# A change to a kernel

A Trainium2 kernel in raw Bass. Each change is traced through the code before it is run; then its result is given, and at the end why.

## The inputs

From the reference program:

~~~python
kernel_name = 'mk_recurrent_d1_jaxref_r8_c8ed87'
_drawn_inputs = setup_inputs
def setup_inputs(seed: int=0):
    np.random.seed(seed)
    _w = jnp.asarray
    def _L0_attn_setup():
        import jax, jax.numpy as jnp
        import numpy as np
        EMBED = 512
        H = 32
        KV = 8
        D = EMBED // H
        REP = H // KV
        def _rope(t, cos, sin):
            t = t.reshape(*t.shape[:-1], 2, D // 2)
            t1, t2 = (t[..., 0, :], t[..., 1, :])
            return jnp.concatenate([t1 * cos - t2 * sin, t1 * sin + t2 * cos], axis=-1)
        key = jax.random.key(seed)
        ks = jax.random.split(key, 7)
        B, S = (1, 256)
        x = jax.random.normal(ks[0], (B, S, EMBED), dtype=jnp.float32)
        wq = jax.random.normal(ks[1], (EMBED, EMBED), dtype=jnp.float32) * 0.02
        bq = jax.random.normal(ks[2], (EMBED,), dtype=jnp.float32) * 0.02
        wk = jax.random.normal(ks[3], (EMBED, KV * D), dtype=jnp.float32) * 0.02
        bk = jax.random.normal(ks[4], (KV * D,), dtype=jnp.float32) * 0.02
        wv = jax.random.normal(ks[5], (EMBED, KV * D), dtype=jnp.float32) * 0.02
        bv = jax.random.normal(ks[6], (KV * D,), dtype=jnp.float32) * 0.02
        return {'x': x, 'wq': wq, 'bq': bq, 'wk': wk, 'bk': bk, 'wv': wv, 'bv': bv}
    _L0_attn_in = _L0_attn_setup()
    def _L0_ffn_setup():
        import jax, jax.numpy as jnp
        import numpy as np
        C_CLAMP = 0.5
        EPS = 1e-06
        key = jax.random.key(seed)
        ks = jax.random.split(key, 6)
        B_, S, D, O, R, E = (4, 256, 512, 512, 16, 8)
        x = jax.random.normal(ks[0], (B_, S, D), dtype=jnp.float32)
        W = jax.random.normal(ks[1], (O, D), dtype=jnp.float32) * (1.0 / np.sqrt(D))
        b = jax.random.normal(ks[2], (O,), dtype=jnp.float32) * 0.01
        A = jax.random.normal(ks[3], (E, D, R), dtype=jnp.float32) * (1.0 / np.sqrt(D))
        Bm = jax.random.normal(ks[4], (E, R, O), dtype=jnp.float32) * (1.0 / np.sqrt(R))
        p_scores = jax.random.uniform(ks[5], (E,), dtype=jnp.float32)
        return {'x': x, 'W': W, 'b': b, 'A': A, 'B': Bm, 'p_scores': p_scores}
    _L0_ffn_in = _L0_ffn_setup()
    _d = {'L0_attn_x': _L0_attn_in['x'], 'L0_attn_wq': _L0_attn_in['wq'], 'L0_attn_bq': _L0_attn_in['bq'], 'L0_attn_wk': _L0_attn_in['wk'], 'L0_attn_bk': _L0_attn_in['bk'], 'L0_attn_wv': _L0_attn_in['wv'], 'L0_attn_bv': _L0_attn_in['bv'], 'L0_ffn_W': _L0_ffn_in['W'], 'L0_ffn_b': _L0_ffn_in['b'], 'L0_ffn_A': _L0_ffn_in['A'], 'L0_ffn_B': _L0_ffn_in['B'], 'L0_ffn_p_scores': _L0_ffn_in['p_scores']}
    _x0 = _d['L0_attn_x']
    _d['L0_attn_x'] = jax.random.normal(jax.random.fold_in(jax.random.key(seed), 1), (1, 1024, 512), dtype=_x0.dtype)
    del _x0
    return _d
def setup_inputs(seed=0):
    import zlib
    import numpy as np
    out = dict(_drawn_inputs(seed))
    spreads = {}
    factors = {'L0_attn_wq': 8.0,
     'L0_attn_bq': 8.0,
     'L0_attn_wk': 8.0,
     'L0_attn_bk': 8.0,
     'L0_attn_wv': 4.183,
     'L0_ffn_W': 2.852,
     'L0_ffn_b': 25.559,
     'L0_ffn_A': 5.79,
     'L0_ffn_B': 5.755,
     'L0_ffn_p_scores': 8.0,
     'L0_attn_bv': 4.493}
    for name, (base, spread) in spreads.items():
        noise = np.random.default_rng([zlib.crc32(name.encode()), seed]).standard_normal(out[name].shape)
        drawn = base * np.exp(spread * noise) if base else spread * noise
        out[name] = jnp.asarray(drawn.astype(out[name].dtype))
    for name, factor in factors.items():
        out[name] = (out[name] * factor).astype(out[name].dtype)
    return out
~~~

## The kernel

This version passes the check below.

~~~python
from contextlib import ExitStack
import numpy as np
import concourse.bass as bass
from concourse import mybir
from concourse.alu_op_type import AluOpType as ALU
F32 = mybir.dt.float32
BF16 = mybir.dt.bfloat16
ACT = mybir.ActivationFunctionType
AX = mybir.AxisListType
P = 128
S = 1024
E = 512
H, KV = 32, 8
D = E // H
REP = H // KV
NT = S // P
NE = E // P
HALF = S // 2
TH = NT // 2
CHUNKS = H // KV
RANK = 128
PARTS = 3
Q_SLOTS = (0, 1, 0, 1, 0, 2)
K_SLOTS = (0, 0, 1, 1, 2, 0)
KR = D * len(Q_SLOTS)
KM = KR + 2
VC = 32
PB = 4
ROW_ORDER = [j // 2 + (D // 2) * (j % 2) for j in range(D)]
PARTNER = [i ^ 8 for i in range(32)]
C_CLAMP, EPS_LN, EPS_M = 0.5, 1e-5, 1e-6
PJ = ([("xT", t, "act") for t in range(4)]
      + [("k", 0, "dve"), ("xT", 4, "act"), ("xT", 5, "act"), ("q", (0, 0), "dve"), ("xT", 6, "act"), ("xT", 7, "act"),
         ("k", 1, "dve"), ("q", (0, 1), "dve"), ("v", 0, "dve"), ("v", 1, "dve")])
MIXED = [("q", (1, 0), 0), ("q", (1, 1), 3), ("u", 0, 4), ("q", (2, 0), 3), ("u", 1, 4), ("q", (2, 1), 3), ("z", 0, 3),
         ("q", (3, 0), 2), ("z", 1, 3), ("q", (3, 1), 2), ("z", 2, 3), ("z", 3, 2)]
for _kind, _i, _rows in MIXED:
    if _kind == "z":
        PJ += [("m", _i, "act")]
    PJ += [(_kind, _i, "act" if _kind == "u" else "dve")]
    if (_kind, _i) == ("z", 1):
        PJ += [("max0", 0, "act")]
PJ_AT = {(kind, i): n for n, (kind, i, _) in enumerate(PJ)}
def emptied(n):
    who = PJ[n][2]
    return who, sum(w == who for _, _, w in PJ[:n + 1])
ST_PER, SM_PER = 66, 34
MAX1_SLOT, MAX0_SLOT = 4, 12
OUT1_SLOT, OUT0_SLOT = 2, 10
def st_score(g, s, h):
    return ST_PER * g + 4 * s + h + (s >= MAX1_SLOT) + (s >= MAX0_SLOT)
def st_max1(g):
    return ST_PER * g + 4 * MAX1_SLOT
def st_max0(g):
    return ST_PER * g + 4 * MAX0_SLOT + 1
def sm_base(g):
    return 31 + SM_PER * g
def sm_score(g, e, first=False):
    return sm_base(g) + e + (1 if e >= 2 * OUT1_SLOT else 0) + (1 if e >= 2 * OUT0_SLOT else 0) \
        + (1 if first and e < 2 * OUT1_SLOT else 0)
def sm_out1(g):
    return sm_base(g) + 2 * OUT1_SLOT
def sm_out0(g):
    return sm_base(g) + 2 * OUT0_SLOT + 1
LAST = KV - 1
SM_LAST = {what: sm_base(LAST) + i for i, what in enumerate((4, "out1", 5, 6, "out0", 7, "tail"))}
LATE_UNITS = {0: [(4, 0), (4, 1)], 1: [(4, 2), (4, 3), (4, NE)], 3: [(5, 0), (5, 1)], 4: [(5, 2), (5, 3)],
              5: [(5, NE), (6, 0)], 6: [(6, 1), (6, 2)], 7: [(6, 3), (6, NE)], 8: [(7, 0)], 9: [(7, 1)],
              11: [(7, 2)], 12: [(7, 3)], 13: [(7, NE)]}
def build(nc, x, wq, wk, wv, biases, bv, wT, b, A, B, p_sc, cosT, sinT, ident, identb, ones, out):
    ctx = ExitStack()
    with ctx:
        def sb(name, shape, dt=F32):
            return ctx.enter_context(nc.sbuf_tensor(name, shape, dt))
        def sem(name):
            return ctx.enter_context(nc.semaphore(name))
        x_sb = sb("x_sb", [P, NT, E])
        n_parts = 3 * PARTS * HALF // 2
        arena = sb("arena", [P, n_parts + 2 * HALF * 2 + NE * E + 2 * S])
        probs = arena[:, 0:PB * REP * HALF].rearrange("p (b h n) -> p b h n", b=PB, h=REP)
        def piece(start, *shape):
            letters = "abcd"[:len(shape)]
            return arena[:, start:start + int(np.prod(shape))].rearrange(
                f"p ({' '.join(letters)}) -> p {' '.join(letters)}", **dict(zip(letters, shape)))
        wq_sb = piece(0, NE, E)
        tables = piece(NE * E, 2, S)
        rot = piece(NE * E + 2 * S, 2, HALF)
        swp = piece(NE * E + 2 * S + 2 * HALF, 2, HALF)
        parts_at = NE * E + 2 * S + 4 * HALF
        parts = arena[:, parts_at:parts_at + n_parts].bitcast(BF16).rearrange(
            "p (b k n) -> p b k n", b=3, k=PARTS)
        cos_sb, sin_sb = tables[:, 0, :], tables[:, 1, :]
        xT_sb = sb("xT_sb", [P, 2 * NE * HALF])
        xT = xT_sb[:, :].rearrange("p (h c n) -> p h c n", h=2, c=NE)
        late_gate = xT_sb[:, 0:NE * HALF].rearrange("p (t n) -> p t n", t=TH)
        wT_sb = sb("wT_sb", [P, NE, E])
        xn = sb("xn", [P, 2, E])
        wkv = sb("wkv", [P, 2, NE, P])
        wk_sb, wv_sb = wkv[:, 0, :, :], wkv[:, 1, :, :]
        heads = wkv[:, :, :, :].rearrange("p a c n -> p a (c n)")
        gated = sb("gated", [P, TH, REP * D])
        A_sb = sb("A_sb", [P, NE, RANK])
        B_sb = sb("B_sb", [RANK, E])
        uT = sb("uT", [RANK, S])
        qA = sb("qA", [KM, 2, KV, REP, HALF], BF16)
        kA = sb("kA", [KM, KV, S], BF16)
        z_sb = sb("z_sb", [P, TH, E])
        late_heads = sb("late_heads", [P, TH, E])
        m_sb = sb("m_sb", [P, 3, E])
        junk = sb("junk", [P, 2, E], BF16)
        zeros = junk[:, 0, :]
        v_sb = sb("v_sb", [P, NT, KV * D])
        vg = sb("vg", [P, NT, VC])
        id_sb = sb("id_sb", [P, P])
        idb_sb = sb("idb_sb", [P, P], BF16)
        b_sb = sb("b_sb", [P, E])
        bv_sb = sb("bv_sb", [P, KV * D])
        bias = sb("bias", [P, CHUNKS + 1, 2])
        p_sb = sb("p_sb", [RANK, 1])
        stats = sb("stats", [P, NT, 6])
        mv = sb("mv", [P, NT, 2])
        rstd = sb("rstd", [P, NT])
        consts = sb("consts", [P, 4])
        norms = sb("norms", [P, NT, 2])
        gam = sb("gam", [P, NT, 2])
        negmax = sb("negmax", [P, 2, 16])
        maxp = sb("maxp", [P, 2, 32], BF16)
        maxT = sb("maxT", [32, 2, P], BF16)
        rsum = sb("rsum", [P, TH * REP])
        scaled = sb("scaled", [P, TH, REP * D])
        sm = ctx.enter_context(nc.psum_tensor("sm", [P, 2, S], F32))
        st = ctx.enter_context(nc.psum_tensor("st", [P, 3, HALF], F32))
        oT = ctx.enter_context(nc.psum_tensor("oT", [P, HALF], F32))
        def pj(n):
            return oT[:, :] if n % 4 == 3 else st[:, n % 4, :]
        x_in = [sem(f"x_in{t}") for t in range(NT)]
        wk_in, wq0_in, wq_in, wv_in, tab_in, ffn_in, small_in = (sem(n) for n in (
            "wk_in", "wq0_in", "wq_in", "wv_in", "tab_in", "ffn_in", "small_in"))
        id_in, ones_in = sem("id_in"), sem("ones_in")
        zeros_set = sem("zeros_set")
        const_set = sem("const_set")
        stats_done, mean_var, eps_added, rstd_done = (sem(n) for n in (
            "stats_done", "mean_var", "eps_added", "rstd_done"))
        xn_done = sem("xn_done")
        pj_full, pj_act, pj_dve = sem("pj_full"), sem("pj_act"), sem("pj_dve")
        cos_mul, swapped, sin_mul = sem("cos_mul"), sem("swapped"), sem("sin_mul")
        rotated, part1, left1, part2, part3 = (sem(n) for n in ("rotated", "part1", "left1", "part2", "part3"))
        stacked = [sem(f"stacked{n}") for n in range(2 + 2 * CHUNKS)]
        norm_done, pow_step, gamma_done = sem("norm_done"), sem("pow_step"), sem("gamma_done")
        gate_in, gate_tanh, gate_done = sem("gate_in"), sem("gate_tanh"), sem("gate_done")
        sm_full, sm_free = sem("sm_full"), sem("sm_free")
        st_full, st_free = sem("st_full"), sem("st_free")
        max_hi, max_parts, max_in = sem("max_hi"), sem("max_parts"), sem("max_in")
        v_ready, pv_done = sem("v_ready"), sem("pv_done")
        heads_out, sums_inv, heads_scaled, heads_gated, group_done = (sem(n) for n in (
            "heads_out", "sums_inv", "heads_scaled", "heads_gated", "group_done"))
        late_copied, late_scaled, late_added = sem("late_copied"), sem("late_scaled"), sem("late_added")
        stored = sem("stored")
        halves = [(kind, i) for kind, i, _ in PJ if kind in "kq"]
        def dense(t):
            return z_sb[:, t, :] if t < TH else late_gate[:, t - TH, :]
        LATE = (KV - 1) * REP * D
        block = ctx.enter_context(nc.Block())
        @block.sync
        def _(sp):
            for t in range(NT):
                sp.dma_start(x_sb[:, t, :], x[t * P:(t + 1) * P, :]).then_inc(x_in[t], 16)
            wq_v = wq.rearrange("(c p) n -> p c n", p=P)
            sp.dma_start(wv_sb, wv.rearrange("(c p) n -> p c n", p=P)).then_inc(wv_in, 16)
            sp.dma_start(wq_sb[:, :, P:E], wq_v[:, :, P:E]).then_inc(wq_in, 16)
            sp.dma_start(A_sb[:, :, :], A.rearrange("(c p) n -> p c n", p=P)).then_inc(ffn_in, 16)
            sp.dma_start(p_sb[:, :], p_sc).then_inc(ffn_in, 16)
            sp.dma_start(idb_sb[:, :], identb).then_inc(small_in, 16)
            sp.dma_start(kA[KR:KM, :, :], ones).then_inc(ones_in, 16)
            sp.dma_start(bv_sb[:, :], bv.partition_broadcast(P)).then_inc(wv_in, 16)
            sp.dma_start(wT_sb[:, :, :], wT.rearrange("(c p) n -> p c n", p=P)).then_inc(ffn_in, 16)
            sp.dma_start(B_sb[:, :], B).then_inc(ffn_in, 16)
            sp.dma_start(b_sb[:, :], b.partition_broadcast(P)).then_inc(ffn_in, 16)
            def maxima_row(g, half):
                sp.dma_start(qA[KR:KM, half, bass.ds(g, 1), :, :].rearrange("p a h (r c) -> p (a h r) c", c=P),
                             maxT[:, half, :]).then_inc(max_in, 16)
            for n, (kind, i) in enumerate(halves):
                if n == len(halves) - 1:
                    sp.wait_ge(pj_act, emptied(PJ_AT["max0", 0])[1])
                    maxima_row(0, 0)
                sp.wait_ge(part3, n + 1)
                for slot in range(len(Q_SLOTS)):
                    rows = slice(slot * D, (slot + 1) * D)
                    if kind == "k":
                        sp.dma_start(kA[rows, :, i * HALF:(i + 1) * HALF],
                                     parts[:, n % 3, K_SLOTS[slot], :]).then_inc(stacked[n], 16)
                    else:
                        c, hh = i
                        sp.dma_start(qA[rows, hh, 2 * c:2 * c + 2, :, :].rearrange("d a h n -> d (a h) n"),
                                     parts[:, n % 3, Q_SLOTS[slot], :]).then_inc(stacked[n], 16)
            def step(g, more):
                sp.wait_ge(st_free, st_max1(g) + 1)
                sp.wait_ge(max_in, 16 * (2 * g + 1))
                maxima_row(g, 1)
                if more:
                    sp.wait_ge(st_free, st_max0(g) + 1)
                    sp.wait_ge(max_in, 16 * (2 * g + 2))
                    maxima_row(g + 1, 0)
            step(0, True)
            with sp.Fori(1, LAST) as g:
                step(g, True)
            step(LAST, False)
            o_t = out.rearrange("(t p) n -> p t n", p=P)
            sp.wait_ge(group_done, KV - 1)
            sp.dma_start(o_t[:, 0:TH, 0:LATE], x_sb[:, 0:TH, 0:LATE]).then_inc(stored, 16)
            for t in range(TH, NT):
                if t == NT - 1:
                    sp.wait_ge(group_done, KV)
                    sp.dma_start(o_t[:, 0:TH, LATE:E], x_sb[:, 0:TH, LATE:E]).then_inc(stored, 16)
                sp.wait_ge(late_added, t - TH + 1)
                sp.dma_start(o_t[:, t, 0:LATE], x_sb[:, t, 0:LATE]).then_inc(stored, 16)
            sp.wait_ge(group_done, KV + 1)
            sp.dma_start(o_t[:, TH:NT, LATE:E], x_sb[:, TH:NT, LATE:E]).then_inc(stored, 16)
            sp.wait_ge(stored, 16 * (TH + 3))
        @block.gpsimd
        def _(pool):
            for n, v in enumerate((-0.5, 0.5, -1.0, 0.0)):
                pool.memset(consts[:, n:n + 1], v).then_inc(const_set, 1)
            pool.memset(vg[:, :, D + 1:VC], 0.0).then_inc(const_set, 1)
            pool.memset(vg[:, :, D:D + 1], 2.0).then_inc(const_set, 1)
            pool.wait_ge(const_set, 6)
            for t in range(NT):
                pool.wait_ge(mean_var, t + 1)
                pool.tensor_scalar(mv[:, t, 1:2], mv[:, t, 1:2], EPS_LN, None, ALU.add).then_inc(eps_added, 1)
                pool.wait_ge(eps_added, t + 1)
                pool.tensor_tensor(rstd[:, t:t + 1], mv[:, t, 1:2], consts[:, 0:1], ALU.pow).then_inc(rstd_done, 1)
            def rope_sum(n):
                pool.wait_ge(sin_mul, n + 1)
                pool.tensor_tensor(rot[:, n % 2, :], rot[:, n % 2, :], swp[:, n % 2, :], ALU.add).then_inc(rotated, 1)
            def left_over(n):
                pool.wait_ge(part1, n + 1)
                pool.tensor_tensor(rot[:, n % 2, :], rot[:, n % 2, :], parts[:, n % 3, 0, :],
                                   ALU.subtract).then_inc(left1, 1)
            def third_part(n):
                pool.wait_ge(part2, n + 1)
                pool.tensor_tensor(parts[:, n % 3, 2, :], rot[:, n % 2, :], parts[:, n % 3, 1, :],
                                   ALU.subtract).then_inc(part3, 1)
            rope_sum(0)
            for n in range(len(halves) - 2):
                left_over(n)
                if n < len(halves) - 3:
                    rope_sum(n + 1)
                third_part(n)
            def split(n):
                rope_sum(n)
                left_over(n)
                third_part(n)
            def gamma(t):
                pool.wait_ge(norm_done, 2 * t + 2)
                pool.tensor_tensor(gam[:, t, :], norms[:, t, :], consts[:, 1:2].broadcast_to((P, 2)),
                                   ALU.pow).then_inc(pow_step, 1)
                pool.wait_ge(pow_step, 4 * t + 1)
                pool.tensor_scalar(gam[:, t, 1:2], gam[:, t, 1:2], EPS_M, None, ALU.add).then_inc(pow_step, 1)
                pool.wait_ge(pow_step, 4 * t + 2)
                pool.tensor_tensor(gam[:, t, 1:2], gam[:, t, 1:2], consts[:, 2:3], ALU.pow).then_inc(pow_step, 1)
                pool.wait_ge(pow_step, 4 * t + 3)
                pool.tensor_tensor(gam[:, t, 0:1], gam[:, t, 0:1], gam[:, t, 1:2], ALU.mult).then_inc(pow_step, 1)
                pool.wait_ge(pow_step, 4 * t + 4)
                pool.tensor_scalar(gam[:, t, 0:1], gam[:, t, 0:1], C_CLAMP, 1.0, ALU.mult,
                                   ALU.min).then_inc(gamma_done, 1)
            def maxima(half, count, filled, emptied_by):
                pool.wait_ge(sm_free, filled)
                if emptied_by is not None:
                    pool.wait_ge(*emptied_by)
                pool.tensor_tensor(maxp[:, half, 0:16], negmax[:, half, :], consts[:, 3:4].broadcast_to((P, 16)),
                                   ALU.add).then_inc(max_hi, 1)
                pool.wait_ge(max_hi, count)
                pool.tensor_tensor(maxp[:, half, 16:32], negmax[:, half, :], maxp[:, half, 0:16],
                                   ALU.subtract).then_inc(max_parts, 1)
            def group_values(g):
                cols = bass.ds(g * D, D)
                pool.tensor_tensor(vg[:, :, 0:D], v_sb[:, :, cols],
                                   bv_sb[:, cols].unsqueeze(1).broadcast_to((P, NT, D)), ALU.add).then_inc(v_ready, 1)
            maxima(0, 1, 16, None)
            gamma(0)
            split(len(halves) - 2)
            gamma(1)
            split(len(halves) - 1)
            pool.wait_ge(pj_dve, emptied(PJ_AT["v", 1])[1])
            pool.wait_ge(wv_in, 32)
            group_values(0)
            gamma(2)
            gamma(3)
            maxima(1, 2, 32, None)
            def finish(g, half, n, gate_at):
                pool.wait_ge(heads_scaled, 2 * g + half + 1)
                cols = bass.ds(g * (REP * D), REP * D)
                ts = slice(half * TH, (half + 1) * TH)
                pool.tensor_tensor(gated[:, :, :], scaled[:, :, :], gate_at[:, :, cols],
                                   ALU.mult).then_inc(heads_gated, 1)
                pool.wait_ge(heads_gated, n + 1)
                pool.tensor_tensor(x_sb[:, ts, cols], x_sb[:, ts, cols], gated[:, :, :],
                                   ALU.add).then_inc(group_done, 1)
            def step(g, first=False):
                if not first:
                    pool.wait_ge(pv_done, 16 * g)
                    group_values(g)
                maxima(0, 2 * g + 3, sm_score(g, 15) + 1,
                       (pj_full, PJ_AT["max0", 0] + 1) if first else (st_full, st_max0(g - 1) + 1))
                if first:
                    pool.wait_ge(gate_done, TH)
                finish(g, 0, g, z_sb)
                maxima(1, 2 * g + 4, sm_score(g, 31) + 1, (st_full, st_max1(g) + 1))
            step(0, first=True)
            with pool.Fori(1, LAST) as g:
                step(g)
            def add_late(t):
                pool.wait_ge(gate_done, t + 1)
                held = late_heads[:, t - TH, 0:LATE]
                pool.tensor_tensor(held, held, late_gate[:, t - TH, 0:LATE], ALU.mult).then_inc(late_scaled, 1)
                pool.wait_ge(late_scaled, t - TH + 1)
                pool.tensor_tensor(x_sb[:, t, 0:LATE], x_sb[:, t, 0:LATE], held, ALU.add).then_inc(late_added, 1)
            pool.wait_ge(pv_done, 16 * LAST)
            group_values(LAST)
            gamma(4)
            gamma(5)
            add_late(4)
            gamma(6)
            add_late(5)
            finish(LAST, 0, LAST, z_sb)
            add_late(6)
            gamma(7)
            add_late(7)
            finish(LAST, 1, LAST + 1, late_gate)
        @block.scalar
        def _(act):
            act.dma_start(id_sb[:, :], ident).then_inc(id_in, 16)
            act.dma_start(wk_sb, wk.rearrange("(c p) n -> p c n", p=P)).then_inc(wk_in, 16)
            act.dma_start(wq_sb[:, :, 0:P], wq.rearrange("(c p) n -> p c n", p=P)[:, :, 0:P]).then_inc(wq0_in, 16)
            act.dma_start(bias[:, :, :], biases).then_inc(small_in, 16)
            act.dma_start(cos_sb, cosT).then_inc(tab_in, 16)
            act.dma_start(sin_sb, sinT).then_inc(tab_in, 16)
            for t in range(NT):
                act.wait_ge(pj_full, PJ_AT["xT", t] + 1)
                act.activation(xT[:, t // TH, :, t % TH * P:(t % TH + 1) * P],
                               pj(PJ_AT["xT", t]).rearrange("p (c n) -> p c n", c=NE), ACT.Copy).then_inc(pj_act, 1)
            def cast(n):
                act.wait_ge(rotated, n + 1)
                if n >= 3:
                    act.wait_ge(stacked[n - 3], 16 * len(Q_SLOTS))
                act.activation(parts[:, n % 3, 0, :], rot[:, n % 2, :], ACT.Copy).then_inc(part1, 1)
                act.wait_ge(left1, n + 1)
                act.activation(parts[:, n % 3, 1, :], rot[:, n % 2, :], ACT.Copy).then_inc(part2, 1)
            for n in range(len(halves) - 2):
                cast(n)
                if n in (5, 6):
                    hh = n - 5
                    e = PJ_AT["u", hh]
                    act.wait_ge(ffn_in, 80)
                    act.wait_ge(pj_full, e + 1)
                    act.activation(uT[:, hh * HALF:(hh + 1) * HALF], pj(e), ACT.Copy,
                                   scale=p_sb[:, 0:1]).then_inc(pj_act, 1)
            def gate_tanh_of(t):
                act.wait_ge(gate_in, t + 1)
                act.activation(m_sb[:, t % 3, :], dense(t), ACT.Tanh, scale=0.5).then_inc(gate_tanh, 1)
            def squares(t):
                n = PJ_AT["m", t]
                act.wait_ge(pj_full, n + 1)
                if t >= 3:
                    act.wait_ge(gate_done, t - 2)
                if t >= 1:
                    act.wait_ge(norm_done, 2 * t)
                act.activation(junk[:, 1, :], pj(n), ACT.Square,
                               accum_out=norms[:, t, 1:2]).then_inc(norm_done, 1)
                act.activation(m_sb[:, t % 3, :], pj(n), ACT.Copy).then_inc(pj_act, 1)
                act.wait_ge(pj_dve, emptied(PJ_AT["z", t])[1])
                act.activation(junk[:, 0, :], z_sb[:, t, :], ACT.Square,
                               accum_out=norms[:, t, 0:1]).then_inc(norm_done, 1)
            squares(0)
            gate_tanh_of(0)
            cast(len(halves) - 2)
            squares(1)
            act.wait_ge(pj_full, PJ_AT["max0", 0] + 1)
            act.activation(maxT[:, 0, :], pj(PJ_AT["max0", 0]).bitcast(BF16)[0:32, 0:P], ACT.Copy).then_inc(pj_act, 1)
            gate_tanh_of(1)
            cast(len(halves) - 1)
            squares(2)
            squares(3)
            gate_tanh_of(2)
            def evacuate(g, half, n, free):
                act.wait_ge(pv_done, 16 * g + 8 * (half + 1))
                if free is not None:
                    act.wait_ge(sm_full, free)
                act.activation(heads[:, half, :], oT[:, :], ACT.Copy).then_inc(heads_out, 1)
            def step(g, first=False, last=False):
                for s in range(16):
                    if s == MAX1_SLOT:
                        act.wait_ge(st_full, st_max1(g) + 1)
                        if not first:
                            act.wait_ge(max_in, 16 * 2 * g)
                        act.activation(maxT[:, 1, :], st[:, st_max1(0) % 3, :].bitcast(BF16)[0:32, 0:P],
                                       ACT.Copy).then_inc(st_free, 1)
                    if s == MAX0_SLOT and last:
                        pass
                    elif s == MAX0_SLOT:
                        act.wait_ge(st_full, st_max0(g) + 1)
                        act.wait_ge(max_in, 16 * (2 * g + 1))
                        act.activation(maxT[:, 0, :], st[:, st_max0(0) % 3, :].bitcast(BF16)[0:32, 0:P],
                                       ACT.Copy).then_inc(st_free, 1)
                    for h in range(REP):
                        late = 1 if last and s >= MAX0_SLOT else 0
                        act.wait_ge(st_full, st_score(g, s, h) + 1 - late)
                        if h == 0 and not (first and s < PB):
                            act.wait_ge(pv_done, 16 * g + s - PB + 1)
                        if first and h == 0 and s in (1, 2):
                            act.wait_ge(part3, len(halves))
                        if first and h == 0 and s == 3:
                            act.wait_ge(stacked[len(halves) - 1], 16 * len(Q_SLOTS))
                        act.activation(probs[:, s % PB, h, :], st[:, (st_score(0, s, h) - late) % 3, :], ACT.Exp,
                                       scale=float(D) ** -0.5).then_inc(st_free, 1)
                        if first and (s, h) == (3, 3):
                            gate_tanh_of(3)
                        if last and (s, h) in ((3, 3), (7, 3), (10, 3), (15, 3)):
                            gate_tanh_of({3: 4, 7: 5, 10: 6, 15: 7}[s])
                        if s == 0 and h == 2 and not first:
                            evacuate(g - 1, 1, 2 * g - 1, sm_base(g - 1) + 2 * OUT1_SLOT + 1)
                        if s == 8 and h == 2:
                            evacuate(g, 0, 2 * g, None if first else sm_out0(g - 1) + 1)
            step(0, first=True)
            with act.Fori(1, LAST) as g:
                step(g)
            step(LAST, last=True)
            evacuate(LAST, 1, 2 * LAST + 1, SM_LAST["out1"] + 1)
        @block.vector
        def _(dve):
            def normalise(t):
                dve.wait_ge(rstd_done, t + 1)
                if t >= 2:
                    dve.wait_ge(pj_full, PJ_AT["xT", t - 2] + 1)
                dve.tensor_scalar(xn[:, t % 2, :], x_sb[:, t, :], mv[:, t, 0:1], rstd[:, t:t + 1],
                                  ALU.subtract, ALU.mult).then_inc(xn_done, 1)
            dve.memset(zeros, 0.0).then_inc(zeros_set, 1)
            for t in range(NT):
                dve.wait_ge(x_in[t], 16)
                dve.bn_stats(stats[:, t, :], x_sb[:, t, :]).then_inc(stats_done, 1)
                dve.wait_ge(stats_done, t + 1)
                dve.bn_aggr(mv[:, t, :], stats[:, t, :]).then_inc(mean_var, 1)
                if t >= 1:
                    normalise(t - 1)
            normalise(NT - 1)
            def rope(kind, i):
                n = halves.index((kind, i))
                col = CHUNKS if kind == "k" else i[0]
                hh = i if kind == "k" else i[1]
                e = PJ_AT[kind, i]
                tok = slice(hh * HALF, (hh + 1) * HALF)
                dve.wait_ge(pj_full, e + 1)
                if n >= 2:
                    dve.wait_ge(part3, n - 1)
                dve.scalar_tensor_tensor(rot[:, n % 2, :], pj(e), bias[:, col, 0:1], cos_sb[:, tok],
                                         ALU.add, ALU.mult).then_inc(cos_mul, 1)
                dve.stream_shuffle(swp[:, n % 2, :], pj(e), PARTNER).then_inc(pj_dve, 1)
                dve.wait_ge(pj_dve, emptied(e)[1])
                dve.scalar_tensor_tensor(swp[:, n % 2, :], swp[:, n % 2, :], bias[:, col, 1:2], sin_sb[:, tok],
                                         ALU.add, ALU.mult).then_inc(sin_mul, 1)
            dve.wait_ge(small_in, 32)
            dve.wait_ge(tab_in, 32)
            for kind, i in halves[:4]:
                rope(kind, i)
            for hh in range(2):
                e = PJ_AT["v", hh]
                dve.wait_ge(pj_full, e + 1)
                dve.tensor_copy(v_sb[:, hh * TH:(hh + 1) * TH, :],
                                pj(e).rearrange("p (t n) -> p t n", t=TH)).then_inc(pj_dve, 1)
            def row_max(n_full, bank, half, r, parts_done):
                dve.wait_ge(sm_full, n_full)
                if parts_done is not None:
                    dve.wait_ge(max_parts, parts_done)
                dve.tensor_reduce(negmax[:, half, r:r + 1], sm[:, bank, :], AX.X, ALU.max,
                                  negate=True).then_inc(sm_free, 1)
            def gate_sum(t):
                dve.wait_ge(gamma_done, t + 1)
                if t < TH:
                    dve.wait_ge(pj_act, emptied(PJ_AT["m", t])[1])
                dve.scalar_tensor_tensor(dense(t), m_sb[:, t % 3, :], gam[:, t, 0:1], dense(t),
                                         ALU.mult, ALU.add).then_inc(gate_in, 1)
            def gate(t):
                dve.wait_ge(gate_tanh, t + 1)
                dve.scalar_tensor_tensor(dense(t), m_sb[:, t % 3, :], 1.0, dense(t),
                                         ALU.add, ALU.mult).then_inc(gate_done, 1)
            gate_work = {("q", (3, 0), 1): (gate_sum, 0), ("z", 1, 0): (gate, 0),
                         ("q", (3, 1), 1): (gate_sum, 1), ("z", 2, 0): (gate, 1),
                         ("z", 3, 1): (gate_sum, 2)}
            n = 0
            for kind, i, rows in MIXED:
                if (kind, i) == ("z", 0):
                    dve.wait_ge(ffn_in, 80)
                for r in range(rows):
                    row_max(n + 1, n % 2, n // 16, n % 16, None)
                    n += 1
                    if (kind, i, r) in gate_work:
                        stage, t = gate_work[kind, i, r]
                        stage(t)
                if kind == "q":
                    rope("q", i)
                if kind == "z":
                    e = PJ_AT["z", i]
                    dve.wait_ge(pj_full, e + 1)
                    dve.tensor_tensor(z_sb[:, i, :], pj(e), b_sb[:, :], ALU.add).then_inc(pj_dve, 1)
            def scale_heads(n_full, bank, n, to, done):
                turned = sm[:, bank, 0:HALF].rearrange("p (t h c) -> p t h c", t=TH, h=REP)
                dve.wait_ge(sm_full, n_full)
                if done is not None:
                    dve.wait_ge(group_done, done)
                dve.reciprocal(rsum[:, :].rearrange("p (t h) -> p t h", t=TH), turned[:, :, :, D]).then_inc(sums_inv, 1)
                dve.wait_ge(sums_inv, n + 1)
                dve.tensor_tensor(to.rearrange("p t (h d) -> p t h d", h=REP), turned[:, :, :, 0:D],
                                  rsum[:, :].rearrange("p (t h) -> p t h", t=TH).unsqueeze(3)
                                  .broadcast_to((P, TH, REP, D)), ALU.mult).then_inc(heads_scaled, 1)
                dve.wait_ge(heads_scaled, n + 1)
                dve.sem_inc(sm_free, 1)
            def hold_heads(g, n_full, bank):
                scale_heads(n_full, bank, 2 * g + 1, late_heads[:, :, bass.ds(g * (REP * D), REP * D)], None)
            def step(g, first=False):
                for e in range(32):
                    if e == 2 * OUT1_SLOT and not first:
                        hold_heads(g - 1, sm_out1(g) + 1, sm_out1(0) % 2)
                    if e == 2 * OUT0_SLOT:
                        scale_heads(sm_out0(g) + 1, sm_out0(0) % 2, 2 * g, scaled[:, :, :], None if first else g)
                    row_max(sm_score(g, e, first) + 1, sm_score(0, e, first) % 2, e // 16, e % 16,
                            2 * g + e // 16 + 1 if e % 16 == 0 else None)
                    if first and e == 2:
                        gate_sum(3)
                    if first and e == 4:
                        gate(2)
                    if first and e == 9:
                        gate(3)
            step(0, first=True)
            with dve.Fori(1, LAST) as g:
                step(g)
            def late_dense(t):
                n = SM_LAST[t]
                unread = uT[:, 0:HALF]
                dve.wait_ge(sm_full, n + 1)
                dve.tensor_tensor(dense(t), sm[:, n % 2, 0:HALF], b_sb[:, :], ALU.add).then_inc(late_copied, 1)
                dve.wait_ge(gate_done, t - 2)
                dve.tensor_copy(m_sb[:, t % 3, :], sm[:, n % 2, HALF:S]).then_inc(late_copied, 1)
                dve.wait_ge(late_copied, 2 * (t - TH) + 2)
                dve.sem_inc(sm_free, 1)
                for k, values in ((1, m_sb[:, t % 3, :]), (0, dense(t))):
                    dve.wait_ge(norm_done, 2 * t + 1 - k)
                    dve.scalar_tensor_tensor(unread, values, 1.0, values, ALU.mult, ALU.mult,
                                             accum_out=norms[:, t, k:k + 1]).then_inc(norm_done, 1)
            late_dense(4)
            hold_heads(LAST - 1, SM_LAST["out1"] + 1, SM_LAST["out1"] % 2)
            gate_sum(4)
            late_dense(5)
            gate(4)
            gate_sum(5)
            late_dense(6)
            gate(5)
            gate_sum(6)
            scale_heads(SM_LAST["out0"] + 1, SM_LAST["out0"] % 2, 2 * LAST, scaled[:, :, :], LAST)
            gate(6)
            late_dense(7)
            gate_sum(7)
            gate(7)
            scale_heads(SM_LAST["tail"] + 1, SM_LAST["tail"] % 2, 2 * LAST + 1, scaled[:, :, :], LAST + 1)
        @block.tensor
        def _(pe):
            def claim(n):
                if n >= 4:
                    who, count = emptied(n - 4)
                    pe.wait_ge(pj_act if who == "act" else pj_dve, count)
            def project(kind, i, weight, columns, moving, rows=0):
                n = PJ_AT[kind, i]
                claim(n)
                for c in range(NE):
                    mm = pe.matmul(pj(n), weight[:, c, columns], moving[:, c, :], start=(c == 0), stop=(c == NE - 1))
                    if c == NE - 1:
                        mm.then_inc(pj_full, 1)
                    if c < rows:
                        next_maximum()
            def turn_tokens(t):
                n = PJ_AT["xT", t]
                pe.wait_ge(xn_done, t + 1)
                claim(n)
                for c in range(NE):
                    mm = pe.transpose(pj(n)[:, c * P:(c + 1) * P], xn[:, t % 2, c * P:(c + 1) * P], id_sb[:, :])
                mm.then_inc(pj_full, 1)
            def keep_warm(count):
                for _ in range(count):
                    pe.matmul(sm[:, 0, 0:HALF], zeros[:, 0:P], zeros[:, :], start=True, stop=True)
            pe.wait_ge(zeros_set, 1)
            keep_warm(13)
            pe.wait_ge(id_in, 16)
            for kind, i, _ in PJ[:PJ_AT["v", 0]]:
                if kind == "xT":
                    turn_tokens(i)
                    keep_warm(2 if i < TH else 0)
                elif kind == "k":
                    pe.wait_ge(wk_in, 16)
                    pe.wait_ge(pj_act, TH * (i + 1))
                    project("k", i, wk_sb, slice(0, P), xT[:, i])
                else:
                    pe.wait_ge(wq0_in, 16)
                    project("q", i, wq_sb, slice(0, P), xT[:, i[1]])
            pe.wait_ge(wv_in, 32)
            for hh in range(2):
                n = PJ_AT["v", hh]
                claim(n)
                for t in range(TH):
                    for c in range(NE):
                        mm = pe.matmul(pj(n)[:, t * P:(t + 1) * P], xT[:, hh, c, t * P:(t + 1) * P], wv_sb[:, c, :],
                                       start=(c == 0), stop=(c == NE - 1))
                mm.then_inc(pj_full, 1)
            pe.wait_ge(wq_in, 16)
            def score_rows(g, e, n, bank, freed):
                half, h, qt = e // 16, (e % 16) // TH, e % TH
                if freed is not None:
                    pe.wait_ge(sm_free, freed)
                for kh in range(2):
                    mm = pe.matmul(sm[:, bank, kh * HALF:(kh + 1) * HALF],
                                   qA[0:KR, half, bass.ds(g, 1), h, qt * P:(qt + 1) * P]
                                   .rearrange("p a n -> p (a n)"),
                                   kA[0:KR, bass.ds(g, 1), kh * HALF:(kh + 1) * HALF].rearrange("p a n -> p (a n)"),
                                   start=True, stop=True)
                mm.then_inc(sm_full, 1)
            entries = iter(range(32))
            def next_maximum():
                e = next(entries)
                for n in {0: (0, 1, 2), 16: (3,)}.get(e, ()):
                    pe.wait_ge(stacked[n], 16 * len(Q_SLOTS))
                score_rows(0, e, e, e % 2, e - 1 if e >= 2 else None)
            def turn_maxima(out_bank, half):
                return pe.transpose(out_bank.bitcast(BF16)[0:32, 0:P], maxp[:, half, :], idb_sb[:, :])
            for kind, i, rows in MIXED:
                if kind == "q":
                    c, hh = i
                    project("q", i, wq_sb, slice(c * P, (c + 1) * P), xT[:, hh], rows)
                if (kind, i) == ("u", 0):
                    pe.wait_ge(ffn_in, 80)
                if kind == "u":
                    project("u", i, A_sb, slice(0, RANK), xT[:, i], rows)
                if kind == "z":
                    dense_tile = xT[:, i // TH, :, i % TH * P:(i % TH + 1) * P]
                    n = PJ_AT["m", i]
                    claim(n)
                    pe.wait_ge(pj_act, emptied(PJ_AT["u", i // TH])[1])
                    pe.matmul(pj(n), uT[:, i * P:(i + 1) * P], B_sb[:, :], start=True, stop=True).then_inc(pj_full, 1)
                    project("z", i, dense_tile, slice(0, P), wT_sb, rows)
                if (kind, i) == ("z", 1):
                    pe.wait_ge(small_in, 32)
                    n = PJ_AT["max0", 0]
                    claim(n)
                    pe.wait_ge(max_parts, 1)
                    turn_maxima(pj(n), 0).then_inc(pj_full, 1)
            pe.wait_ge(const_set, 6)
            pe.wait_ge(ones_in, 16)
            def claim_bank(bank):
                claim(4 + max(n for n in range(len(PJ)) if n % 4 == bank))
            for n in range(4, len(halves) - 2):
                pe.wait_ge(stacked[n], 16 * len(Q_SLOTS))
            def values(g, s, exps, free):
                kt = s % NT
                pe.wait_ge(st_free, exps)
                if kt == 0:
                    if free is None and s == 0:
                        claim_bank(3)
                    if free is not None:
                        pe.wait_ge(heads_out, free)
                    if s == 0:
                        pe.wait_ge(v_ready, g + 1)
                for h in range(REP):
                    mm = pe.matmul(oT[h * VC:(h + 1) * VC, :], vg[:, kt, :], probs[:, s % PB, h, :],
                                   start=(kt == 0), stop=(kt == NT - 1))
                mm.then_inc(pv_done, 1)
            def turn_heads(half, bank, n_heads, freed):
                pe.wait_ge(heads_out, n_heads)
                pe.wait_ge(sm_free, freed)
                for t in range(TH):
                    mm = pe.transpose(sm[:, bank, t * P:(t + 1) * P], heads[:, half, t * P:(t + 1) * P], id_sb[:, :])
                mm.then_inc(sm_full, 1)
            def late_unit(t, c):
                n = SM_LAST[t]
                if c == 0:
                    pe.wait_ge(sm_free, n - 1)
                if c < NE:
                    pe.matmul(sm[:, n % 2, 0:HALF], xT[:, 1, c, (t - TH) * P:(t - TH + 1) * P], wT_sb[:, c, :],
                              start=(c == 0), stop=(c == NE - 1))
                else:
                    pe.matmul(sm[:, n % 2, HALF:S], uT[:, t * P:(t + 1) * P], B_sb[:, :],
                              start=True, stop=True).then_inc(sm_full, 1)
            def step(g, first=False, last=False):
                for s in range(16):
                    half, kt = s // NT, s % NT
                    fewer = 1 if last and s >= MAX0_SLOT else 0
                    def score_cols(h):
                        n = st_score(g, s, h) - fewer
                        if first and s == 0 and h < 3:
                            claim_bank(h)
                        else:
                            pe.wait_ge(st_free, n - 2)
                        pe.matmul(st[:, (st_score(0, s, h) - fewer) % 3, :],
                                  kA[:, bass.ds(g, 1), kt * P:(kt + 1) * P].rearrange("p a n -> p (a n)"),
                                  qA[:, half, bass.ds(g, 1), h, :].rearrange("p a n -> p (a n)"),
                                  start=True, stop=True).then_inc(st_full, 1)
                    def next_rows(e):
                        if not last:
                            n = sm_score(g, e, first)
                            score_rows(g + 1, e, n, sm_score(0, e, first) % 2, n - 1)
                    if s == MAX1_SLOT:
                        pe.wait_ge(max_parts, 2 * g + 2)
                        pe.wait_ge(st_free, st_max1(g) - 2)
                        turn_maxima(st[:, st_max1(0) % 3, :], 1).then_inc(st_full, 1)
                    if s == MAX0_SLOT and not last:
                        pe.wait_ge(max_parts, 2 * g + 3)
                        pe.wait_ge(st_free, st_max0(g) - 2)
                        turn_maxima(st[:, st_max0(0) % 3, :], 0).then_inc(st_full, 1)
                    if s % NT == 0:
                        pe.wait_ge(max_in, 16 * (2 * g + half + 1))
                    score_cols(0)
                    if s == OUT1_SLOT and not first:
                        n = SM_LAST["out1"] if last else sm_out1(g)
                        turn_heads(1, (n if last else sm_out1(0)) % 2, 2 * g, n - 1)
                    if s == OUT0_SLOT:
                        n = SM_LAST["out0"] if last else sm_out0(g)
                        turn_heads(0, (n if last else sm_out0(0)) % 2, 2 * g + 1, n - 1)
                    if last:
                        units = list(LATE_UNITS.get(s, ()))
                    next_rows(2 * s)
                    if last and units:
                        late_unit(*units.pop(0))
                    score_cols(1)
                    if s > 0:
                        values(g, s - 1, st_score(g, s - 1, 3) + 1 - (1 if last and s - 1 >= MAX0_SLOT else 0),
                               None if first and s == 1 else 2 * g + (s - 1) // NT)
                    elif not first:
                        values(g - 1, 15, st_score(g - 1, 15, 3) + 1, None)
                    if last and units:
                        late_unit(*units.pop(0))
                    score_cols(2)
                    next_rows(2 * s + 1)
                    if last and units:
                        late_unit(*units.pop(0))
                    score_cols(3)
            step(0, first=True)
            for n in range(len(halves) - 2, len(halves)):
                pe.wait_ge(stacked[n], 16 * len(Q_SLOTS))
            with pe.Fori(1, LAST) as g:
                step(g)
            step(LAST, last=True)
            values(LAST, 15, st_score(LAST, 15, 3), None)
            turn_heads(1, SM_LAST["tail"] % 2, 2 * LAST + 2, SM_LAST["tail"] - 1)
def kernel(L0_attn_x, L0_attn_wq, L0_attn_bq, L0_attn_wk, L0_attn_bk, L0_attn_wv, L0_attn_bv,
           L0_ffn_W, L0_ffn_b, L0_ffn_A, L0_ffn_B, L0_ffn_p_scores):
    import concourse.bacc as bacc
    from concourse.bass_utils import run_bass_kernel_spmd
    def rows(a):
        a = np.asarray(a)
        a = a.reshape(*a.shape[:-1], -1, KV, D)[..., ROW_ORDER]
        return np.moveaxis(a, -1, -2).reshape(*a.shape[:-3], -1)
    def columns(a):
        own = a.reshape(-1, D, KV)
        partner = own.reshape(-1, D // 2, 2, KV)[:, :, ::-1].reshape(own.shape)
        return np.stack([own, partner], -1).reshape(-1, P, 2)
    inv_freq = np.float32(1.0) / np.float32(10000.0) ** (np.arange(0, D, 2, dtype=np.float32) / np.float32(D))
    ang = np.arange(S, dtype=np.float32)[:, None] * inv_freq[None, :]
    sign = np.array([-1.0 if d < D // 2 else 1.0 for d in ROW_ORDER], np.float32)
    pair = [d % (D // 2) for d in ROW_ORDER]
    cosT = np.repeat(np.cos(ang).T[pair], KV, axis=0)
    sinT = np.repeat(np.sin(ang).T[pair] * sign[:, None], KV, axis=0)
    f = {
        "x": np.asarray(L0_attn_x).reshape(S, E),
        "wq": rows(L0_attn_wq),
        "wk": rows(L0_attn_wk),
        "wv": np.asarray(L0_attn_wv),
        "biases": np.concatenate([columns(rows(L0_attn_bq)), columns(rows(L0_attn_bk))]).transpose(1, 0, 2),
        "bv": np.asarray(L0_attn_bv),
        "wT": np.asarray(L0_ffn_W).T,
        "b": np.asarray(L0_ffn_b),
        "A": np.asarray(L0_ffn_A).transpose(1, 0, 2).reshape(E, RANK),
        "B": np.asarray(L0_ffn_B).reshape(RANK, E),
        "p_sc": np.repeat(np.asarray(L0_ffn_p_scores), RANK // len(L0_ffn_p_scores))[:, None],
        "cosT": cosT.astype(np.float32),
        "sinT": sinT.astype(np.float32),
        "ident": np.eye(P, dtype=np.float32),
        "ones": np.ones((KM - KR, KV, S), np.float32).astype(mybir.dt.np(BF16)),
        "identb": np.eye(P, dtype=np.float32).astype(mybir.dt.np(BF16)),
    }
    nc = bacc.Bacc("TRN2", target_bir_lowering=False, num_devices=1)
    arrays = {f"in_{k}": np.ascontiguousarray(v) for k, v in f.items()}
    args = {k: nc.dram_tensor(f"in_{k}", v.shape, mybir.dt.from_np(v.dtype), kind="ExternalInput").ap()
            for k, v in ((k, arrays[f"in_{k}"]) for k in f)}
    out = nc.dram_tensor("out", (S, E), F32, kind="ExternalOutput").ap()
    build(nc, out=out, **args)
    r = run_bass_kernel_spmd(nc, [arrays], core_ids=[0])
    return r.results[0]["out"].reshape(1, S, E)
~~~

## The check

Each version is built for the chip and then run in the instruction-level simulator with its race detector on. The run must end, and the outputs must be finite and agree with the reference within bounds. A version can fail by a data race, a semaphore race, a deadlock, NaN or inf, wrong values, a read of memory that it has not written, or a refusal by the build. The simulator fills memory that was never written with NaN and refuses most reads of bytes that still belong to an earlier tile.

## Change 1, to the kernel above

~~~diff
--- before.py
+++ after.py
@@ -45,8 +45,8 @@
     who = PJ[n][2]
     return who, sum(w == who for _, _, w in PJ[:n + 1])
 ST_PER, SM_PER = 66, 34
-MAX1_SLOT, MAX0_SLOT = 4, 12
-OUT1_SLOT, OUT0_SLOT = 2, 10
+MAX1_SLOT, MAX0_SLOT = 3, 11
+OUT1_SLOT, OUT0_SLOT = 5, 13
 def st_score(g, s, h):
     return ST_PER * g + 4 * s + h + (s >= MAX1_SLOT) + (s >= MAX0_SLOT)
 def st_max1(g):
~~~

### Trace

1. Single hunk. `MAX1_SLOT, MAX0_SLOT` go from 4, 12 to 3, 11: they place the two maxima transposes in the three-bank `st` ring, through `st_score`, `st_max1`, `st_max0`, and touch `st_full`, `st_free`, `maxT`, `max_parts`, `max_in`. `OUT1_SLOT, OUT0_SLOT` go from 2, 10 to 5, 13: they place the two head transposes in the `sm` ring, through `sm_score`, `sm_out1`, `sm_out0`, and touch `sm_full`, `sm_free`, `heads`, `heads_out`.

2. Numbering of the `st` ring. At g=0, (2,3) is 11, `st_max1` is 12, and (3,0) is 12+1=13. (10,3) is 44, `st_max0` is 45, (11,0) is 46. The ring is gap free; 66 per group is a multiple of 3, so banks stay fixed. PE, ACT and the counts all use these functions.

3. Numbering of the `sm` ring. In the first step e=0 is 31+0+1=32, e=9 is 41, e=10 is 31+10+1=42, e=25 is 57, `sm_out0(0)` is 31+27=58, and e=26 is 59. In a middle step e=9 is base+9, out1 base+10, e=10 base+11. DVE runs its out blocks at e == 2*OUT, and PE turns heads at s == OUT before row 2*s, so both orders agree.

4. Does an earlier maximum starve in step 0? PE at s=3 needs `max_parts` 2, from `maxima(1, 2, 32, None)`, whose rows all come from the MIXED phase. At s=11 it needs 3, from `maxima(0, 3, ...)` on row 15, which PE issues at s=7. Pool does that before `finish(0, 0, ...)`, which waits for the heads turned at s=13. These waits run forward.

5. Does a middle step reuse `heads` too soon? `evacuate(g - 1, 1, ...)` waits for `sm_base(g - 1) + 2 * OUT1_SLOT + 1`, that is the previous turn of half 1 has completed; half 0 waits for `sm_out0(g - 1) + 1`. Both follow the moved constants. PE at s=5 needs `heads_out` 2g, given by ACT at (0,2), and at s=13 needs 2g+1, given at (8,2). That is ordered.

6. Last step, `sm` order. SM_LAST is fixed: 4, out1, 5, 6, out0, 7, tail. `(5,0)` starts at s=3, before out1 at s=5, but only `(5, NE)` increments `sm_full`, and at s=5 the turn comes before the units. Similarly out0 at s=13 precedes `(7, NE)`. Unit `(5,0)` waits for base+1, the freeing of tile 4, whose bank it takes. The increments therefore keep the SM_LAST order.

7. Who else depends on out1 in the last step? DVE runs `late_dense(4)`, `hold_heads(LAST - 1, SM_LAST["out1"] + 1, ...)`, then `gate_sum(4)`. `gate_sum(4)` is the fifth `gate_in` increment, since tiles 0..3 gave four. So `gate_in` 5 needs out1 turned by PE, at s=5 after `score_cols(0)`.

8. ACT in the last step calls `gate_tanh_of(4)` after the exp of (3,3): `act.wait_ge(gate_in, t + 1)`, value 5. Can PE reach s=5 with ACT held there? Let k be the `st` index of (3,3), 462+12+3+1=478. When that exp completes, `st_free` reaches k+1=479. PE's rule is `pe.wait_ge(st_free, n - 2)`: (4,0) is 479 and needs 477; (4,1) is 480, needs 478; (4,2) is 481, needs 479. (4,3) is 482 and needs 480, which is the exp of (4,0). ACT runs that only after `gate_tanh_of(4)`.

9. Does anything else raise `st_free`? Only ACT does, from the exps and the maxima copies. The max1 copy at s=3 is already counted as index 474, and max0 is skipped when last. PE therefore stops at (4,3), DVE stops in `hold_heads` on `sm_full`, and ACT stops on `gate_in`: ACT needs DVE, DVE needs PE, PE needs ACT. With the old slot 2, PE reached out1 before ACT's wait; at 5 it cannot.

10. Could a failure come first? Moved accesses keep their guards: `maxima_row` still waits for `st_free` of the copy, the copy waits for the previous `max_in`, and score rows read only 0:KR, apart from the maxima rows being written. No earlier unordered access appears. The closed cycle in group 7 is independent of timing, so the forecast is a hang after groups 0..6 complete.

Verdict before the run: it deadlocks (chance of passing: 3 in 100).

### Result

The version deadlocked.

~~~text
DeadlockException: Deadlock detected!
simulate(): machine quiescent with 24 timeline(s) still parked — deadlock:
  core 0 I-1164: parked on SemWait { wait: SyncWait { sync_type: semaphore, id: 148, ant_name: Some("gate_in"), wait_mode: sem_ge_imm, wait_value: Some(5), wait_reg: None }, receive_overhead_ns: 8 }
  core 0 I-1756: parked on SemWait { wait: SyncWait { sync_type: semaphore, id: 151, ant_name: Some("sm_full"), wait_mode: sem_ge_imm, wait_value: Some(271), wait_reg: None }, receive_overhead_ns: 7 }
  core 0 I-201: parked on SemWait { wait: SyncWait { sync_type: semaphore, id: 167, ant_name: Some("late_added"), wait_mode: sem_ge_imm, wait_value: Some(1), wait_reg: None }, receive_overhead_ns: 0 }
  core 0 I-3388: parked on SemWait { wait: SyncWait { sync_type: semaphore, id: 154, ant_name: Some("st_free"), wait_mode: sem_ge_imm, wait_value: Some(480), wait_reg: None }, receive_overhead_ns: 29 }
  core 0 I-458: parked on SemWait { wait: SyncWait { sync_type: semaphore, id: 145, ant_name: Some("norm_done"), wait_mode: sem_ge_imm, wait_value: Some(12), wait_reg: None }, receive_overhead_ns: 35 }
[cut]
~~~

## Trying a fix

Steps 7 to 9 found this cycle: ACT waits for `gate_in` 5, DVE for `sm_full` 271, which is 269+1+1 for out1, and PE for `st_free` 480. ACT's wait has to follow (4,3), so that PE passes the turn at slot 5; the new slots stay.

~~~diff
--- before.py
+++ after.py
@@ -416,6 +416,6 @@
                         if first and (s, h) == (3, 3):
                             gate_tanh_of(3)
-                        if last and (s, h) in ((3, 3), (7, 3), (10, 3), (15, 3)):
-                            gate_tanh_of({3: 4, 7: 5, 10: 6, 15: 7}[s])
+                        if last and (s, h) in ((4, 3), (7, 3), (10, 3), (15, 3)):
+                            gate_tanh_of({4: 4, 7: 5, 10: 6, 15: 7}[s])
                         if s == 0 and h == 2 and not first:
                             evacuate(g - 1, 1, 2 * g - 1, sm_base(g - 1) + 2 * OUT1_SLOT + 1)
~~~

With (4,3) done, PE can issue up to (5,2), past the out1 turn and `(5, NE)`, so `hold_heads` and `gate_sum(4)` finish. The later tanh calls need tile 5 from slot 5, tile 6 from slot 7, and out0 with tile 7 from slot 13, before their waits at slots 7, 10 and 15. The remaining risk is a hidden race in the last group, but its buffers keep their counted guards. Chance of passing: 92 in 100.

The patched version passed the check.

The run confirms that one moved call cures the cycle and that slots 3, 11, 5 and 13 work with it; the patched version was not run on a chip. The try's "has to follow (4,3)" is too strong: (5,0), number 483, needs `st_free` 481, so following (4,1) would already let the turn go. The patch gives up the earlier place of tile 4's tanh, four exps sooner; By the same count `OUT1_SLOT` = 4 would also let PE turn the heads, after (4,0), while ACT is held. Neither of these two alternatives was run.

## Why change 1 failed

The deciding rule is that a consumer may block inside an in-order stream only where the producer can still reach the instruction that releases it. It comes from the code's waits: `pe.wait_ge(st_free, n - 2)` limits how far scores run ahead. The turn at slot 2 lay before the held exp and protected the kernel. A chip would hang too: the Trainium skill's hang-debugging page names unsatisfiable semaphore waits as a cause. No chip run is shown.

The trace in hindsight. The forecast was right. Steps 7 to 9 decided it and hold. The numbering in steps 2 and 3 holds on a recount. The result settles the question of step 10: nothing stopped the run before the hang in the last step. The end of step 10 says too much, though, with "after groups 0..6 complete": the out1 turn that PE never reaches carries the second half of group 6's heads, so `hold_heads(LAST - 1, ...)` is stuck and group 6 is not complete. It is the steps 0 to 6 of the group loop that PE and ACT have finished. The patched version passed with all four moved slots, so the hang hid no second fault that the check finds.

To carry over. When a fixed slot of an in-order instruction stream is moved, check it against waits pinned to literal slots on the other engines, here `(3, 3)` in the last step, and count how far the ring lets the producer run while the consumer is held.
